# Graph network: normalised edge and node features, segment sums, message updates

A Trainium2 kernel in raw Bass, and a series of changes to it. Each change is traced through the code, then its result is given.

The kernel walks a list of ticks, each of kind SRC, DST or DENSE, and every engine runs its own `step` over them at fixed offsets, partly unrolled and partly in `Fori` bodies of four ticks. Per tick X is loaded or gathered, the vector engine takes statistics and runs a sixteen-step chain for the reciprocal root, the scalar engine applies activations into W and H1, and Pool adds BT, multiplies by GM and, for DST ticks, forms ZH. The tensor engine makes the neighbour sums, the hidden layer in PS[1], the aggregate in PS[3], and the transposes and dense update in PS[0] and PS[2]. Buffers rotate by two or four. Order between engines comes from counting semaphores; inside the steps most awaited values come from `t.at`, which derives them from the tick number.

## The inputs

The reference program's inputs, by name, type and shape:

~~~text
x: float32 [50000, 128]
src: int32 [12500]
dst: int32 [12500]
edge_attr_128: float32 [12500, 128]
L0_gnn_W1: float32 [128, 512]
L0_gnn_b1: float32 [512]
L0_gnn_W2: float32 [512, 128]
L0_gnn_b2: float32 [128]
L0_gnn_gamma: float32 [128]
L0_gnn_beta: float32 [128]
L1_gnn_mw1: float32 [256, 128]
L1_gnn_mb1: float32 [128]
L1_gnn_uw1: float32 [256, 128]
L1_gnn_ub1: float32 [128]
L1_gnn_uw2: float32 [128, 128]
L1_gnn_ub2: float32 [128]
~~~

## The kernel

This version passes the check below. Parts that the changes do not touch are left out, as marked.

~~~python
from contextlib import ExitStack
import concourse.bass as bass
from concourse import mybir
F32 = mybir.dt.float32
I32 = mybir.dt.int32
BF16 = mybir.dt.bfloat16
ALU = mybir.AluOpType
ACT = mybir.ActivationFunctionType
AX_X = mybir.AxisListType.X
P = 128
G = 7
GR = G * P
BODY = 4
EPS = 1e-5
FAR = 1 << 17
MAGIC = 1597463007.0
CHAIN = 16
SRC, DST, DENSE = "src", "dst", "dense"
def plan(n_edge_groups, n_dense_groups):
    first = [SRC, DENSE] * n_edge_groups
    gap = [DENSE] * 4
    second = [DST, DENSE] * n_edge_groups
# ... lines 23 to 35 left out
    def __init__(self, s, body=None, bodies=1):
        self.s, self.body, self.bodies = s, body, bodies
    def at(self, f, back=0):
        q = self.s - back
        if self.body is None:
            return f(q)
        step = f(q + BODY) - f(q)
        assert f(q + (self.bodies - 1) * BODY) == f(q) + (self.bodies - 1) * step
        return f(q) + (self.body * step if step else 0)
def gnn_program(nc, x, e, src_t, dst_t, prev_t, keys, after, ident, edge_no, w1, b1, w2, b2, gamma, beta,
                mw1, mb1, uw1, ub1, uw2, ub2, out):
    N, D = x.shape
    NT = src_t.shape[1]
    NE = NT * P
    NG = NT // G
    HID = w1.shape[1]
    HC = HID // P
    ND = -(-N // GR)
    assert D == P and NT % G == 0 and NG % 2 == 0
    kinds, loops, src_span = plan(NG, ND)
    NQ = len(kinds)
    MEET = src_span + 1
    TICKS = NQ + 8
    def is_kind(q, *which):
        return 0 <= q < NQ and kinds[q] in which
    def exists(q):
        return 0 <= q < NQ
    def count(q, *which):
        return sum(k in which for k in kinds[:max(q + 1, 0)])
    def number(q):
        return count(q, kinds[q]) - 1
    def x_loads(q):
        return sum(16 for i in range(q % 4, q + 1, 4) if kinds[i] == DENSE)
    def x_gathers(q):
        return 16 * G * ((count(q, SRC, DST) - 1) // 2 + 1)
    def wait_x(eng, t, x_loaded, x_gathered, back=0):
        q = t.s - back
        if kinds[q] == DENSE:
            eng.wait_ge(x_loaded[q % 4], t.at(x_loads, back))
        else:
            eng.wait_ge(x_gathered[(count(q, SRC, DST) - 1) % 2], t.at(x_gathers, back))
    def ring(q, each=16):
        return (number(q) // 2 + 1) * each
    def stores(q, *which):
        return sum(16 for i in range(q % 2, min(q + 1, NQ), 2) if kinds[i] in which)
    def dense_row(q):
        n = number(q)
        return 0 if n == 0 else N - GR * (ND - n)
    def run(eng, step, first, ticks, loops, meets={}):
        s = first
        for lo, hi in [*loops, (ticks, ticks)]:
            for s in range(s, lo):
                if s in meets:
                    meets[s]()
                step(Tick(s))
            if hi > lo:
                with eng.Fori(0, (hi - lo) // BODY) as body:
                    for u in range(BODY):
                        step(Tick(lo + u, body, (hi - lo) // BODY))
            s = hi
    ctx = ExitStack()
    with ctx:
        def sb(name, shape, dt=F32):
            return ctx.enter_context(nc.sbuf_tensor(name, shape, dt))
        def sem(name):
            return ctx.enter_context(nc.semaphore(name))
        def sems(name, n):
            return [sem(f"{name}_{i}") for i in range(n)]
        def tiles(name, n):
            return [sb(f"{name}_{i}", [P, G, D]) for i in range(n)]
        v_d = nc.dram_tensor("v_scratch", (NE + P, D), F32).ap()
        m_d = nc.dram_tensor("msg_scratch", (NE + P, D), F32).ap()
        fix_d = nc.dram_tensor("sum_scratch", (NE, D), F32).ap()
        hs_d = nc.dram_tensor("h1_src_scratch", (NE, D), F32).ap()
        hd_d = nc.dram_tensor("h1_dst_scratch", (NE, D), F32).ap()
        zd_d = nc.dram_tensor("x1_h1_dst_scratch", (NE, D), F32).ap()
        slot_d = nc.dram_tensor("slot_of_node_scratch", (N, 1), I32).ap()
        X = tiles("x_in", 4)
        XB = tiles("x_beta", 4)
        W = tiles("work", 4)
        Z = tiles("x1", 4)
        H1 = tiles("h1", 2)
        ZH = tiles("x1_h1", 2)
        Y = tiles("y", 2)
        HT = tiles("h1T", 2)
        S1 = tiles("silu", 2)
        E = tiles("e_in", 2)
        V = tiles("v", 2)
        VG = [sb(f"v_window_{i}", [P, G + 1, D]) for i in range(2)]
        KR = [sb(f"key_row_{i}", [P, GR], I32) for i in range(2)]
        EQ = sb("equal", [P, G + 1, 2 * P])
        KC = sb("key_col_group", [P, G + 1])
        UT = sb("uT", [P, GR])
        HD = sb("hidden", [P, HC, GR])
        IX = [sb(f"gather_index_{i}", [P, G], I32) for i in range(2)]
        MX = [sb(f"map_index_{i}", [P, G], I32) for i in range(2)]
        MV = [sb(f"map_value_{i}", [P, G], I32) for i in range(2)]
        ST = [sb(f"stats_{i}", [P, 3, G, 6]) for i in range(2)]
        RS = [sb(f"rstd_{i}", [P, 3, G]) for i in range(2)]
        NB = [sb(f"minus_mean_rstd_{i}", [P, 3, G]) for i in range(2)]
        CS = sb("chain", [P, 8, 3, G])
# ... lines 137 to 139 left out
        RB = sb("relu_b1", [P, HC, P])
        CR = sb("c_row", [P, D])
        GM = sb("gamma_row", [P, D])
        BT = sb("beta_row", [P, D])
        MW = sb("MW1", [P, 2, D])
        UW = sb("UW1", [P, 2, D])
        U2 = sb("UW2", [P, D])
        UB = sb("UB1", [P, 1])
        ID = sb("ident", [P, P])
        BR = sb("bias_rows", [3, 3, D])
        BS = sb("bias_rest", [3, 3, 3, D])
        BH = sb("bias_high", [3, 3, 3, D], BF16)
        B3 = sb("bias_parts", [3, 3, 4, D], BF16)
        ONE3 = sb("ones3", [3, P], BF16)
        ONES = sb("ones", [P, P])
        SRCI = sb("src_index", [P, NT], I32)
        DSTI = sb("dst_key", [P, NT + 1], I32)
        PRVI = sb("prev_key", [P, NT], I32)
        ENO = sb("edge_number", [P, NT], I32)
        KCF = sb("key_col", [P, NT + 1])
        PKF = sb("prev_key_f", [P, NT])
        ENF = sb("edge_number_f", [P, NT])
        LEAD = sb("leader", [P, NT])
        DGI = sb("dst_gather_index", [P, NT], I32)
        LIX = sb("leader_index", [P, NT], I32)
        SLOT = sb("slot_of_src", [P, NT], I32)
        BAD = sb("bad", [P, 4])
        FST = sb("first_of_key", [P, NT])
        FM = sb("first_in_chunk", [P, 1])
        AFT = sb("edges_to_the_end", [P, NT])
        ZERO = sb("zeros", [3, 512], BF16)
        SINK = sb("sink", [1, 1])
        BADI = sb("bad_i", [1, 1], I32)
        FARI = sb("far", [80, N // 80], I32)
        PS = [ctx.enter_context(nc.psum_tensor(f"ps{i}", [P, 1024], F32)) for i in range(4)]
        HALVES = ((0, 512), (512, GR))
        def flat(t):
            return t[:].rearrange("p t d -> p (t d)")
        def each(row):
            return row[:].unsqueeze(1).broadcast_to([P, G, D])
        def edge_rows(d, row, n=G):
            return d[bass.ds(row, n * P), :].rearrange("(t p) d -> p t d", p=P)
        def node_rows(d, row):
            return d[bass.ds(row, GR), :].rearrange("(p t) d -> p t d", t=G)
# ... lines 184 to 200 left out
        sums_done = sems("sums_done", 2)
        sums_moved = sems("sums_moved", 2)
        x_loaded = sems("x_loaded", 4)
        x_gathered = sems("x_gathered", 2)
        x_beta = sem("x_beta_done")
        h_done = sem("h_done")
        g_done = sem("g_done")
        n_done = sem("n_done")
        mul_done = sem("mul_done")
        z_done = sem("z_done")
        st_done = sem("st_done")
        chain_done = sem("chain_done")
        h1_done = sem("h1_done")
        zh_done = sem("zh_done")
        e_loaded = sems("e_loaded", 2)
        v_done = sem("v_done")
        v_stored = sems("v_stored", 2)
        window_loaded = sems("window_loaded", 2)
        kc_done = sem("kc_done")
# ... lines 220 to 264 left out
        def equal_tiles(dve, row):
            for j in range(G + 1):
                lo, hi = max(j - 1, 0) * P, min(j + 1, G) * P
                at = P if j == 0 else 0
                ins = dve.tensor_scalar(EQ[:, j, at:at + hi - lo], row[:, lo:hi], KC[:, j:j + 1], None, ALU.is_equal)
            return ins
        def neighbour_sums(pe, ps, rows):
            for u in range(G):
                own = u * P, (u + 1) * P
                pe.matmul(ps[:, own[0]:own[1]], rows[:, u, :], EQ[:, u, P:2 * P],
                          start=(u * P % 512 == 0), stop=False, skip_group_check=True)
                ins = pe.matmul(ps[:, own[0]:own[1]], rows[:, u + 1, :], EQ[:, u + 1, 0:P],
                                start=False, stop=True, skip_group_check=True)
            return ins
        def bias(pe, ps, which):
            for lo, hi in HALVES:
                pe.matmul(ps[:, lo:hi], ONE3[:], B3[:, which].rearrange("k t d -> k (t d)")[:, 0:hi - lo],
                          start=True, stop=False, skip_group_check=True)
        def take_waits(pool):
            pool.tensor_tensor(SINK[:], ONES[0:1, 0:1], ONES[0:1, 0:1], ALU.mult)
        EDGE_TICKS = NG + 3
        edge_loops = [(4, 4 + (NG - 4) // BODY * BODY)]
        def group(t, back=0):
            return t.at(lambda q: q, back), 0 <= t.s - back < NG
# ... lines 289 to 308 left out
        def messages_pool(pool, last_edge):
            pool.wait_ge(h1_stored[0], stores(NQ, SRC, DST))
            pool.wait_ge(slot_kept, NG)
            def step(t):
# ... lines 313 to 328 left out
        def messages_pe(pe):
            pe.wait_ge(ht_done, ND)
            pe.wait_ge(hid_act, HC * NG)
            pe.wait_ge(silu_done, ND)
            pe.wait_ge(y_done, ND)
            pe.wait_ge(g_done, NQ)
            def step(t):
# ... lines 336 to 364 left out
        def messages_act(act):
            act.wait_ge(u_done, ND)
            for k in range(2):
                act.wait_ge(y_stored[k], 16 * (ND // 2))
            def step(t):
                s = t.s
                i, there = group(t)
                if there:
                    act.wait_ge(mt_done, i + 1)
                    if s >= 2:
                        act.wait_ge(mm_done, i - 1)
                    act.copy(flat(HT[s % 2]), PS[0][:, 0:GR]).then_inc(mh_done, 1)
                i, there = group(t, 2)
                if there:
                    act.wait_ge(mm_done, i + 1)
                    if s >= 4:
                        act.wait_ge(msg_stored[s % 2], t.at(lambda q: 16 * (q // 2), 2))
                    act.activation(flat(Y[s % 2]), PS[2 + s % 2][:, 0:GR], ACT.Silu).then_inc(msg_done, 1)
            run(act, step, 0, EDGE_TICKS, edge_loops)
        def messages_vector(dve):
            dve.wait_ge(y_mm, ND)
            def step(t):
                s = t.s
                i, there = group(t)
                if there:
                    dve.wait_ge(mt_done, i + 1)
                    if s >= 2:
                        dve.wait_ge(mm_done, i - 1)
                    dve.tensor_copy(flat(S1[s % 2]), PS[1][:, 0:GR]).then_inc(me_done, 1)
            run(dve, step, 0, EDGE_TICKS, edge_loops)
        def update_sync(sp):
            sp.wait_ge(seg_done, NG)
            sp.wait_ge(eq_done, NG)
            sp.wait_ge(h1_done, NQ)
# ... lines 399 to 413 left out
        def update_vector(dve):
            def step(t):
                s = t.s
                i, there = group(t)
                if there:
# ... lines 419 to 428 left out
                    if s >= 2:
                        dve.wait_ge(um_done, i - 1)
                    dve.tensor_copy(flat(HT[k]), PS[1][:, 0:GR]).then_inc(uh_done, 1)
                i, there = group(t, 2)
                if there:
# ... lines 434 to 436 left out
                    if s >= 4:
                        dve.wait_ge(scattered[k], t.at(lambda q: 16 * G * (q // 2), 2))
                    dve.tensor_tensor(flat(Y[k]), PS[3][:, 0:GR], flat(Z[(s - 2) % 4]), ALU.add).then_inc(uy_done, 1)
            run(dve, step, 0, EDGE_TICKS, edge_loops)
        def update_act(act):
            def step(t):
                s = t.s
                i, there = group(t)
                if there:
                    k = s % 2
                    act.wait_ge(us_done, i + 1)
                    if s >= 2:
                        act.wait_ge(um_done, i - 1)
                    act.copy(flat(W[k]), PS[0][:, 0:GR]).then_inc(ua_done, 1)
                i, there = group(t, 1)
                if there:
# ... lines 453 to 499 left out
        def update_pool(pool, last_node):
            for k in range(2):
                pool.wait_ge(y_stored[k], 16 * (ND // 2))
                pool.wait_ge(over[k], 16 * G * (NG // 2))
            def step(t):
# ... lines 505 to 522 left out
        def flagged(eng):
            return eng.value_load(BADI[0:1, 0:1])
        SETS = 1 + NT
        def leaders_sync(sp):
            sp.wait_ge(flag_ready, 1)
            with sp.If(flagged(sp)):
                with sp.Fori(0, NG) as c:
                    sp.wait_ge(first_done, c * (3 * NT) + 1)
                    sp.dma_start(KR[0][:], keys[bass.ds(c * GR, GR)].partition_broadcast(P)).then_inc(first_in, 16)
                    sp.dma_start(UT[:], after[bass.ds(c * GR, GR)].partition_broadcast(P)).then_inc(first_in, 16)
        def leaders_vector(dve):
            product = flat(EQ)[:, 0:GR]
            with dve.If(flagged(dve)):
                dve.memset(FST[:], 0.0).then_inc(first_done, 1)
                dve.wait_ge(first_done, 1)
                with dve.Fori(0, NG) as c:
                    with dve.Fori(0, NT) as i:
# ... lines 540 to 543 left out
                        dve.scalar_tensor_tensor(out=product, in0=KR[0][:], scalar=KC[:, 0:1], in1=UT[:],
                                                 op0=ALU.is_equal, op1=ALU.mult).then_inc(first_done, 1)
                        dve.wait_ge(first_done, n + 1)
                        dve.tensor_reduce(out=FM[:], in_=product, axis=AX_X, op=ALU.max).then_inc(first_done, 1)
                        dve.wait_ge(first_done, n + 2)
                        dve.tensor_tensor(FST[:, bass.ds(i, 1)], FST[:, bass.ds(i, 1)], FM[:], ALU.max).then_inc(first_done, 1)
                        dve.wait_ge(first_done, n + 3)
                dve.tensor_scalar(AFT[:], ENO[:], -1.0, float(NE), ALU.mult, ALU.add).then_inc(first_ends, 1)
                dve.wait_ge(first_ends, 1)
                dve.tensor_tensor(LEAD[:], AFT[:], FST[:], ALU.is_equal).then_inc(first_ends, 1)
# ... lines 554 to 585 left out
        def sums_vector(dve, layer):
            with dve.If(flagged(dve)):
                with dve.Fori(0, NG) as i:
                    with dve.Fori(0, NG) as j:
                        dve.wait_ge(targets[layer], i * 32 + 16)
                        dve.wait_ge(sums_mm[layer], i * SETS + j * G + 1)
                        dve.tensor_copy(KC[:], KCF[:, bass.ds(j * G, G + 1)]).then_inc(sums_key[layer], 1)
                        dve.wait_ge(sums_key[layer], i * (NG + 1) + j + 1)
                        for v in range(G):
                            dve.wait_ge(sums_mm[layer], i * SETS + j * G + v + 1)
                            dve.tensor_scalar(HD[:, 0, :], KR[0][:], KC[:, v:v + 1], None,
                                              ALU.is_equal).then_inc(sums_equal[layer], 1)
                    dve.wait_ge(sums_mm[layer], (i + 1) * SETS)
                    dve.wait_ge(sums_equal[layer], (i + 1) * NT)
                    dve.tensor_copy(KC[:, 0:G], LEAD[:, bass.ds(i * G, G)]).then_inc(sums_key[layer], 1)
                    dve.wait_ge(sums_key[layer], (i + 1) * (NG + 1))
                    for u in range(G):
                        ins = dve.tensor_scalar(V[0][:, u, :], PS[1][:, u * P:(u + 1) * P], KC[:, u:u + 1], None, ALU.mult)
                    ins.then_inc(sums_done[layer], 1)
                dve.wait_ge(sums_done[layer], NG)
        def setup_vector(dve):
            done = [0]
            def then(ins):
                done[0] += 1
                ins.then_inc(prep, 1)
                dve.wait_ge(prep, done[0])
# ... lines 612 to 645 left out
            then(dve.tensor_scalar(tmp3, LEAD[:], -float(FAR), float(FAR), ALU.mult, ALU.add))
            dve.tensor_tensor(LIX[:], tmp3, KCF[:, 0:NT], ALU.add).then_inc(ready, 1)
        SETUP_STEPS = 13
        block = ctx.enter_context(nc.Block())
        CONSTS = [(W1[:], w1), (W2[:], w2.rearrange("(c p) d -> p c d", p=P)),
# ... lines 651 to 656 left out
        TABLES = [(DSTI[:], dst_t), (PRVI[:], prev_t), (SRCI[:], src_t), (ENO[:], edge_no)]
        @block.sync
        def _(sp):
# ... lines 660 to 667 left out
            def step(t):
                s = t.s
                if is_kind(s + 3, DENSE):
                    if s >= 1:
                        sp.wait_ge(h_done, t.at(lambda q: q + 1, 1))
                        sp.wait_ge(x_beta, t.at(lambda q: q + 1, 1))
                    sp.dma_start(X[(s + 3) % 4][:], node_rows(x, t.at(dense_row, -3))).then_inc(x_loaded[(s + 3) % 4], 16)
                if is_kind(s + 3, SRC):
                    n = number(s + 3)
# ... lines 677 to 679 left out
                if is_kind(s + 3, DST):
                    n = number(s + 3)
                    if n >= 2:
                        sp.wait_ge(seg_done, t.at(lambda q: number(q) - 1, -3))
                    row = t.at(lambda q: number(q) * GR, -3)
                    sp.dma_start(VG[n % 2][:], edge_rows(v_d, row, G + 1)).then_inc(window_loaded[n % 2], 16)
# ... lines 686 to 690 left out
                if is_kind(s - 5, SRC, DST):
                    sp.wait_ge(h1_done, t.at(lambda q: q + 1, 5))
                    to = hs_d if kinds[s - 5] == SRC else hd_d
                    sp.dma_start(edge_rows(to, t.at(lambda q: number(q) * GR, 5)), H1[(s - 5) % 2][:]).then_inc(h1_stored[(s - 5) % 2], 16)
                if is_kind(s - 6, DST):
                    n = number(s - 6)
                    sp.wait_ge(zh_done, t.at(lambda q: number(q) + 1, 6))
                    sp.dma_start(edge_rows(zd_d, t.at(lambda q: number(q) * GR, 6)), ZH[n % 2][:]).then_inc(zh_stored[n % 2], 16)
                if is_kind(s - 8, DENSE):
                    n = number(s - 8)
                    sp.wait_ge(y_done, t.at(lambda q: number(q) + 1, 8))
                    if n == 1:
                        sp.wait_ge(y_stored[0], 16)
                    sp.dma_start(node_rows(out, t.at(dense_row, 8)), Y[n % 2][:]).then_inc(y_stored[n % 2], 16)
            def meet():
                for n in range(2):
                    sp.wait_ge(v_stored[n], 16 * (NG // 2))
                sp.wait_ge(slots_cleared, 48)
                sums_sync(sp, 0)
            run(sp, step, -3, TICKS + 1, loops, {0: lambda: leaders_sync(sp), MEET: meet})
            for n in range(2):
                sp.wait_ge(y_stored[n], 16 * (ND // 2))
            sp.wait_ge(h1_stored[0], stores(NQ, SRC, DST))
            for n in range(2):
                sp.wait_ge(zh_stored[n], 16 * (NG // 2))
            messages_sync(sp)
            sp.wait_ge(seg_done, NG)
            sp.wait_ge(eq_done, NG)
            sums_sync(sp, 1)
            update_sync(sp)
        @block.gpsimd
        def _(pool):
# ... lines 723 to 730 left out
            last_node = pool.to_reg(N - 1)
            last_edge = pool.to_reg(NE - 1)
            def step(t):
                s = t.s
                if exists(s - 1):
                    wait_x(pool, t, x_loaded, x_gathered, 1)
                    if s >= 5:
                        pool.wait_ge(z_done, t.at(lambda q: q - 3, 1))
                    pool.tensor_tensor(XB[(s - 1) % 4][:], X[(s - 1) % 4][:], each(BT), ALU.add).then_inc(x_beta, 1)
                if exists(s - 3):
                    pool.wait_ge(n_done, t.at(lambda q: q + 1, 3))
                    pool.tensor_tensor(W[(s - 3) % 4][:], W[(s - 3) % 4][:], each(GM), ALU.mult).then_inc(mul_done, 1)
                if is_kind(s + 3, SRC, DST):
                    n = count(s + 3, SRC, DST) - 1
                    index = SRCI if kinds[s + 3] == SRC else DGI
                    pool.tensor_copy(IX[n % 2][:], index[:, bass.ds(t.at(lambda q: number(q) * G, -3), G)]).then_inc(index_done, 1)
                    if s >= 1:
                        pool.wait_ge(h_done, t.at(lambda q: q + 1, 1))
                        pool.wait_ge(x_beta, t.at(lambda q: q + 1, 1))
                    pool.wait_ge(index_done, t.at(lambda q: count(q, SRC, DST), -3))
                    take_waits(pool)
                    for u in range(G):
                        pool.indirect_dma_start(
                            out=X[(s + 3) % 4][:, u, :], out_offset=None, in_=x,
                            in_offset=bass.IndirectOffsetOnAxis(ap=IX[n % 2][:, u:u + 1], axis=0),
                            bounds_check=last_node, oob_is_err=False).then_inc(x_gathered[n % 2], 16)
                if is_kind(s - 5, DST):
                    n = number(s - 5)
                    pool.wait_ge(h1_done, t.at(lambda q: q + 1, 5))
                    if n >= 2:
                        pool.wait_ge(zh_stored[n % 2], t.at(lambda q: ring(q) - 16, 5))
                    pool.tensor_tensor(ZH[n % 2][:], Z[(s - 5) % 4][:], H1[(s - 5) % 2][:], ALU.add).then_inc(zh_done, 1)
                if is_kind(s, SRC):
                    n = number(s)
                    if s == 0:
                        pool.wait_ge(slots_cleared, 48)
                    if n >= 2:
                        pool.wait_ge(slots_set[n % 2], t.at(lambda q: ring(q, 16 * G) - 16 * G))
                    pool.tensor_copy(MX[n % 2][:], LIX[:, bass.ds(t.at(lambda q: number(q) * G), G)]).then_inc(map_index_done, 1)
                    pool.tensor_copy(MV[n % 2][:], ENO[:, bass.ds(t.at(lambda q: number(q) * G), G)]).then_inc(map_index_done, 1)
                    pool.wait_ge(map_index_done, t.at(lambda q: 2 * count(q, SRC)))
# ... lines 772 to 792 left out
                if is_kind(s - 1, DST):
                    n = number(s - 1)
                    pool.wait_ge(slots_got[n % 2], t.at(lambda q: ring(q, 16 * G), 1))
                    pool.tensor_copy(SLOT[:, bass.ds(t.at(lambda q: number(q) * G, 1), G)], MV[n % 2][:]).then_inc(slot_kept, 1)
            run(pool, step, -3, TICKS, loops)
# ... lines 798 to 800 left out
        def _(act):
            act.wait_ge(ready, 1)
            def step(t):
                s = t.s
                if 0 <= s < NQ + 4:
                    act.wait_ge(chain_done, t.at(lambda q: CHAIN * (q + 1)))
                    rs, nb = RS[s % 2], NB[s % 2]
                if exists(s):
                    if s >= 4:
                        act.wait_ge(z_done, t.at(lambda q: q - 3))
                    for u in range(G):
                        ins = act.activation(W[s % 4][:, u, :], X[s % 4][:, u, :], ACT.Relu,
                                             bias=nb[:, 0, u:u + 1], scale=rs[:, 0, u:u + 1])
                    ins.then_inc(h_done, 1)
                if exists(s - 2):
                    act.wait_ge(g_done, t.at(lambda q: q + 1, 2))
                    for u in range(G):
                        ins = act.activation(W[(s - 2) % 4][:, u, :], W[(s - 2) % 4][:, u, :], ACT.Identity,
                                             bias=nb[:, 1, u:u + 1], scale=rs[:, 1, u:u + 1])
                    ins.then_inc(n_done, 1)
                def hidden(c, back):
                    act.wait_ge(hid_mm, t.at(lambda q: number(q) * HC + c + 1, back))
                    if number(s - back) >= 1:
                        act.wait_ge(agg_mm, t.at(lambda q: (number(q) - 1) * HC + c + 1, back))
                    act.activation(HD[:, c, :], PS[1][:, 0:GR], ACT.Relu, bias=B1[:, c:c + 1], scale=1.0).then_inc(hid_act, 1)
                if is_kind(s + 1, DST):
                    hidden(2, -1)
                if is_kind(s - 5, DENSE):
                    n = number(s - 5)
                    act.wait_ge(u_done, t.at(lambda q: number(q) + 1, 5))
                    if n >= 2:
                        act.wait_ge(y_mm, t.at(lambda q: number(q) - 1, 5))
                    act.activation(flat(S1[n % 2]), PS[0][:, 0:GR], ACT.Silu, bias=UB[:, 0:1], scale=1.0).then_inc(silu_done, 1)
                if is_kind(s + 2, DST):
                    act.wait_ge(seg_done, t.at(lambda q: number(q) + 1, -2))
                    if number(s + 2) >= 1:
                        act.wait_ge(hid_mm, t.at(lambda q: number(q) * HC, -2))
                    act.copy(UT[:], PS[1][:, 0:GR]).then_inc(ut_done, 1)
                    hidden(0, -2)
                if is_kind(s + 1, DST):
                    hidden(3, -1)
                if exists(s - 4):
                    q = s - 4
                    act.wait_ge(z_done, t.at(lambda q: q + 1, 4))
                    if is_kind(q - 2, DST):
                        act.wait_ge(zh_done, t.at(lambda q: number(q) + 1, 6))
                    if is_kind(q - 2, DENSE):
                        act.wait_ge(y_mm, t.at(lambda q: number(q) + 1, 6))
                    if is_kind(q - 2, SRC, DST):
                        act.wait_ge(h1_stored[q % 2], t.at(lambda q: stores(q, SRC, DST), 6))
                    for u in range(G):
                        ins = act.activation(H1[q % 2][:, u, :], Z[q % 4][:, u, :], ACT.Relu,
# ... lines 853 to 860 left out
        def _(pe):
# ... lines 862 to 868 left out
            def step(t):
                s = t.s
                def hidden(c, back):
                    if c == 0:
                        pe.wait_ge(ut_done, t.at(lambda q: number(q) + 1, back))
                    else:
                        pe.wait_ge(hid_act, t.at(lambda q: number(q) * HC + c, back))
                    for lo, hi in HALVES:
                        ins = pe.matmul(PS[1][:, lo:hi], W1[:, c * P:(c + 1) * P], UT[:, lo:hi], start=True, stop=True)
                    ins.then_inc(hid_mm, 1)
                def aggregate(c, back):
                    if c == 0:
                        if number(s - back) >= 1:
                            pe.wait_ge(g_done, t.at(lambda q: q - 1, back))
                        bias(pe, PS[3], 0)
                    pe.wait_ge(hid_act, t.at(lambda q: number(q) * HC + c + 1, back))
                    for u in range(G):
                        ins = pe.matmul(PS[3][:, u * P:(u + 1) * P], HD[:, c, u * P:(u + 1) * P], W2[:, c, :],
                                        start=False, stop=(c == HC - 1), skip_group_check=True)
                    ins.then_inc(agg_mm, 1)
                if is_kind(s + 1, DST):
                    hidden(2, -1)
                if is_kind(s - 6, DENSE):
                    n = number(s - 6)
                    if n >= 1:
                        pe.wait_ge(y_done, t.at(lambda q: number(q), 6))
                    bias(pe, PS[2], 2)
                    for rows in (Z[(s - 6) % 4], H1[(s - 6) % 2]):
                        for lo, hi in HALVES:
                            pe.matmul(PS[2][:, lo:hi], ID[:], flat(rows)[:, lo:hi], start=False, stop=False,
                                      skip_group_check=True)
                    pe.wait_ge(silu_done, t.at(lambda q: number(q) + 1, 6))
                    for u in range(G):
                        ins = pe.matmul(PS[2][:, u * P:(u + 1) * P], S1[n % 2][:, u, :], U2[:],
                                        start=False, stop=True, skip_group_check=True)
                    ins.then_inc(y_mm, 1)
                if is_kind(s, DST):
                    aggregate(2, 0)
                if is_kind(s - 5, DENSE):
                    pe.wait_ge(h1_done, t.at(lambda q: q + 1, 5))
                    if number(s - 5) >= 1:
                        pe.wait_ge(silu_done, t.at(lambda q: number(q), 5))
                    for u in range(G):
                        ins = pe.transpose(PS[0][:, u * P:(u + 1) * P], H1[(s - 5) % 2][:, u, :], ID[:])
                    ins.then_inc(t_done, 1)
                if is_kind(s + 1, DST):
                    hidden(3, -1)
                if is_kind(s, DST):
                    aggregate(3, 0)
                if is_kind(s - 5, DENSE):
                    pe.wait_ge(ht_done, t.at(lambda q: number(q) + 1, 5))
                    for lo, hi in HALVES:
                        ins = pe.matmul(PS[0][:, lo:hi], UW[:, 0, :], flat(HT[number(s - 5) % 2])[:, lo:hi], start=True, stop=True)
                    ins.then_inc(u_done, 1)
                if is_kind(s + 1, DST):
                    aggregate(0, -1)
                    aggregate(1, -1)
                if is_kind(s + 2, DST):
                    n = number(s + 2)
                    pe.wait_ge(window_loaded[n % 2], t.at(lambda q: ring(q, 32), -2))
                    pe.wait_ge(eq_done, t.at(lambda q: number(q) + 1, -2))
                    if n >= 1:
                        pe.wait_ge(hid_act, t.at(lambda q: number(q) * HC, -2))
                    neighbour_sums(pe, PS[1], VG[n % 2]).then_inc(seg_done, 1)
                    hidden(0, -2)
                    hidden(1, -2)
# ... lines 935 to 941 left out
        def _(dve):
            setup_vector(dve)
            def chain(t, k):
                s = t.s
                if not 0 <= s - 1 < NQ + 4:
                    return
                st, rs, nb = ST[(s - 1) % 2], RS[(s - 1) % 2], NB[(s - 1) % 2]
                total, diff, m2, sq, var, r, a, b = (CS[:, i] for i in range(8))
                need = {0: 0, 1: 0, 2: 0, 3: 2, 4: 4, 5: 5}.get(k, k)
                if need:
                    dve.wait_ge(chain_done, t.at(lambda q: CHAIN * q + need, 1))
                if k == 0:
                    if s >= 2:
                        dve.wait_ge(chain_done, t.at(lambda q: CHAIN * q, 1))
                    dve.wait_ge(st_done, t.at(lambda q: q + 1, 1))
                    if s >= 3:
                        last = 7 if exists(s - 7) else 5 if exists(s - 5) else 3
                        dve.wait_ge({7: h1_done, 5: n_done, 3: h_done}[last], t.at(lambda q: q + 1, last))
                if k == 0:
                    ins = dve.tensor_tensor(total, st[:, :, :, 1], st[:, :, :, 4], ALU.add)
                elif k == 1:
                    ins = dve.tensor_tensor(diff, st[:, :, :, 1], st[:, :, :, 4], ALU.subtract)
                elif k == 2:
                    ins = dve.scalar_tensor_tensor(out=m2, in0=st[:, :, :, 2], scalar=EPS * D, in1=st[:, :, :, 5],
                                                   op0=ALU.add, op1=ALU.add)
                elif k == 3:
                    ins = dve.scalar_tensor_tensor(out=sq, in0=diff, scalar=0.25, in1=diff, op0=ALU.mult, op1=ALU.mult)
                elif k == 4:
                    ins = dve.scalar_tensor_tensor(out=var, in0=m2, scalar=1.0 / D, in1=sq, op0=ALU.mult, op1=ALU.add)
                elif k == 5:
                    ins = dve.tensor_scalar(r.bitcast(I32), var.bitcast(I32), -0.5, MAGIC, ALU.mult, ALU.add)
                elif k < 15:
                    if k % 3 == 0:
                        ins = dve.tensor_tensor(a, r, r, ALU.mult)
                    elif k % 3 == 1:
                        ins = dve.scalar_tensor_tensor(out=b, in0=var, scalar=-0.5, in1=a, op0=ALU.mult, op1=ALU.mult)
                    else:
                        ins = dve.scalar_tensor_tensor(out=rs[:] if k == 14 else r, in0=b, scalar=1.5, in1=r,
                                                       op0=ALU.add, op1=ALU.mult)
                else:
                    ins = dve.scalar_tensor_tensor(out=nb[:], in0=total, scalar=-0.5, in1=rs[:], op0=ALU.mult, op1=ALU.mult)
                ins.then_inc(chain_done, 1)
            def step(t):
                s = t.s
                stats = None
                chain(t, 0)
                chain(t, 1)
                chain(t, 2)
                if exists(s):
                    wait_x(dve, t, x_loaded, x_gathered)
                for u in range(G):
                    if exists(s):
                        stats = dve.bn_stats(ST[s % 2][:, 0, u, :], X[s % 4][:, u, :])
                    chain(t, 3 + u)
                if exists(s - 2):
                    w = W[(s - 2) % 4]
                    dve.wait_ge(h_done, t.at(lambda q: q + 1, 2))
                    if is_kind(s - 2, SRC):
                        n = number(s - 2)
                        dve.wait_ge(e_loaded[n % 2], t.at(ring, 2))
                        if n >= 2:
                            dve.wait_ge(v_stored[n % 2], t.at(lambda q: ring(q) - 16, 2))
                        dve.tensor_tensor(V[n % 2][:], w[:], E[n % 2][:], ALU.add).then_inc(v_done, 1)
                    if is_kind(s - 2, DST):
                        dve.wait_ge(agg_mm, t.at(lambda q: (number(q) + 1) * HC, 2))
                        dve.tensor_tensor(flat(w), flat(w), PS[3][:, 0:GR], ALU.add).then_inc(g_done, 1)
                    else:
                        dve.tensor_tensor(w[:], w[:], each(CR), ALU.add).then_inc(g_done, 1)
                chain(t, 10)
                chain(t, 11)
                if exists(s - 2):
                    dve.wait_ge(g_done, t.at(lambda q: q + 1, 2))
                for u in range(G):
                    if exists(s - 2):
                        stats = dve.bn_stats(ST[s % 2][:, 1, u, :], W[(s - 2) % 4][:, u, :])
                    if u < 4:
                        chain(t, 12 + u)
                    if u == 4 and exists(s - 4):
                        dve.wait_ge(mul_done, t.at(lambda q: q + 1, 4))
                        dve.wait_ge(x_beta, t.at(lambda q: q + 1, 4))
                        if s >= 8:
                            dve.wait_ge(h1_done, t.at(lambda q: q + 1, 8))
                            if is_kind(s - 8, DST):
                                dve.wait_ge(zh_done, t.at(lambda q: number(q) + 1, 8))
                            if is_kind(s - 8, DENSE):
                                dve.wait_ge(y_mm, t.at(lambda q: number(q) + 1, 8))
                        dve.tensor_tensor(Z[s % 4][:], W[s % 4][:], XB[s % 4][:], ALU.add).then_inc(z_done, 1)
                if exists(s - 4):
                    dve.wait_ge(z_done, t.at(lambda q: q + 1, 4))
                    for u in range(G):
                        stats = dve.bn_stats(ST[s % 2][:, 2, u, :], Z[s % 4][:, u, :])
                if stats is not None:
                    stats.then_inc(st_done, 1)
                if is_kind(s + 2, DST):
                    n = number(s + 2)
                    dve.tensor_copy(KC[:], KCF[:, bass.ds(t.at(lambda q: number(q) * G, -2), G + 1)]).then_inc(kc_done, 1)
                    dve.wait_ge(window_loaded[n % 2], t.at(lambda q: ring(q, 32), -2))
                    if n >= 1:
                        dve.wait_ge(seg_done, t.at(lambda q: number(q), -2))
                    dve.wait_ge(kc_done, t.at(lambda q: number(q) + 1, -2))
                    ins = equal_tiles(dve, KR[n % 2])
                    ins.then_inc(eq_done, 1)
                if is_kind(s - 7, DENSE):
                    n = number(s - 7)
                    dve.wait_ge(y_mm, t.at(lambda q: number(q) + 1, 7))
                    if n >= 2:
                        dve.wait_ge(y_stored[n % 2], t.at(lambda q: ring(q) - 16, 7))
                    dve.tensor_copy(flat(Y[n % 2]), PS[2][:, 0:GR]).then_inc(y_done, 1)
                if is_kind(s - 6, DENSE):
                    n = number(s - 6)
                    dve.wait_ge(t_done, t.at(lambda q: number(q) + 1, 6))
                    if n >= 2:
                        dve.wait_ge(u_done, t.at(lambda q: number(q) - 1, 6))
                    dve.tensor_copy(flat(HT[n % 2]), PS[0][:, 0:GR]).then_inc(ht_done, 1)
            run(dve, step, -1, TICKS, loops, {MEET + 1: lambda: sums_vector(dve, 0)})
            messages_vector(dve)
            dve.wait_ge(agg_mm, HC * NG)
            sums_vector(dve, 1)
            update_vector(dve)
def kernel(x, src, dst, edge_attr_128, L0_gnn_W1, L0_gnn_b1, L0_gnn_W2, L0_gnn_b2, L0_gnn_gamma, L0_gnn_beta,
           L1_gnn_mw1, L1_gnn_mb1, L1_gnn_uw1, L1_gnn_ub1, L1_gnn_uw2, L1_gnn_ub2):
    import numpy as np
    import concourse.bacc as bacc
    from concourse.bass_utils import run_bass_kernel_spmd
# ... lines 1066 to 1076 left out
    def by_tile(a):
        return np.ascontiguousarray(a.reshape(-1, P).T)
# ... lines 1079 to 1086 left out
    aps = [nc.dram_tensor(k, a.shape, mybir.dt.from_np(a.dtype), kind="ExternalInput").ap() for k, a in arrays.items()]
    out = nc.dram_tensor("out", (n, d), F32, kind="ExternalOutput").ap()
# ... lines 1089 to 1092 left out
~~~

## The check

Each version is built for the chip and then run in the instruction-level simulator with its race detector on. The run must end, and the outputs must be finite and agree with the reference within bounds. A version can fail by a data race (a PSUM bank conflict among them), a semaphore race, a deadlock, NaN or inf, wrong values, a read of memory that it has not written, or a refusal by the build. The simulator fills memory that was never written with NaN and refuses most reads of bytes that still belong to an earlier tile.

## Change 1, to the kernel above

~~~diff
--- before.py
+++ after.py
@@ -78,6 +78,10 @@
         return (number(q) // 2 + 1) * each
     def stores(q, *which):
         return sum(16 for i in range(q % 2, min(q + 1, NQ), 2) if kinds[i] in which)
+    def mul_on_pool(q):
+        return kinds[q] == DENSE
+    def pool_muls(q):
+        return sum(mul_on_pool(i) for i in range(q + 1))
     def dense_row(q):
         n = number(q)
         return 0 if n == 0 else N - GR * (ND - n)
@@ -207,6 +211,7 @@
         g_done = sem("g_done")
         n_done = sem("n_done")
         mul_done = sem("mul_done")
+        dve_mul_done = sem("dve_mul_done")
         z_done = sem("z_done")
         st_done = sem("st_done")
         chain_done = sem("chain_done")
@@ -737,7 +742,7 @@
                     if s >= 5:
                         pool.wait_ge(z_done, t.at(lambda q: q - 3, 1))
                     pool.tensor_tensor(XB[(s - 1) % 4][:], X[(s - 1) % 4][:], each(BT), ALU.add).then_inc(x_beta, 1)
-                if exists(s - 3):
+                if exists(s - 3) and mul_on_pool(s - 3):
                     pool.wait_ge(n_done, t.at(lambda q: q + 1, 3))
                     pool.tensor_tensor(W[(s - 3) % 4][:], W[(s - 3) % 4][:], each(GM), ALU.mult).then_inc(mul_done, 1)
                 if is_kind(s + 3, SRC, DST):
@@ -1008,6 +1013,9 @@
                     else:
                         dve.tensor_tensor(w[:], w[:], each(CR), ALU.add).then_inc(g_done, 1)
                 chain(t, 10)
+                if exists(s - 4) and not mul_on_pool(s - 4):
+                    dve.wait_ge(n_done, t.at(lambda q: q + 1, 4))
+                    dve.tensor_tensor(W[s % 4][:], W[s % 4][:], each(GM), ALU.mult).then_inc(dve_mul_done, 1)
                 chain(t, 11)
                 if exists(s - 2):
                     dve.wait_ge(g_done, t.at(lambda q: q + 1, 2))
@@ -1017,7 +1025,10 @@
                     if u < 4:
                         chain(t, 12 + u)
                     if u == 4 and exists(s - 4):
-                        dve.wait_ge(mul_done, t.at(lambda q: q + 1, 4))
+                        if mul_on_pool(s - 4):
+                            dve.wait_ge(mul_done, t.at(pool_muls, 4))
+                        else:
+                            dve.wait_ge(dve_mul_done, t.at(lambda q: q + 1 - pool_muls(q), 4))
                         dve.wait_ge(x_beta, t.at(lambda q: q + 1, 4))
                         if s >= 8:
                             dve.wait_ge(h1_done, t.at(lambda q: q + 1, 8))
~~~

The multiplication of W by GM stays on Pool for dense ticks and moves to the vector engine, under the new semaphore dve_mul_done, for all others. Two things are to be checked: whether the vector engine's new wait on n_done depends on nothing later in its own queue, and whether the pool_muls counts awaited before the add into Z match the increments of mul_done and dve_mul_done.

At vector step s, `dve.wait_ge(n_done, t.at(lambda q: q + 1, 4))` asks for s - 3, the Identity activations of tick s - 4. The scalar engine issues them in its step s - 2, which opens on chain_done 16(s - 1). `chain` in vector step s - 1 handles index s - 2 and ends at exactly that count. The g_done of tick s - 4 and the z_done of tick s - 6, also needed there, come from vector step s - 2. What now follows the wait, chain(t, 11) to chain step 15, has index s - 1 and serves scalar step s - 1. The wait needs nothing behind it.

`pool_muls(q)` counts DENSE ticks in 0..q, and Pool adds one to mul_done for each, in tick order. The vector engine adds one to dve_mul_done for each other tick, and `q + 1 - pool_muls(q)` counts those. In SRC, DENSE, SRC, DENSE, tick 3 awaits mul_done 2 and tick 2 awaits dve_mul_done 2, each its own product. The Trainium skill (VectorE: DVE Perf Modes) says that the gap after a vector op does not make a same-engine read after write safe and that a semaphore does; this wait supplies one before the add into Z.

Verdict: it passes the check.

Result: the version passed the check.

## Change 2, to the kernel above

~~~diff
--- before.py
+++ after.py
@@ -987,12 +987,6 @@
                 chain(t, 0)
                 chain(t, 1)
                 chain(t, 2)
-                if exists(s):
-                    wait_x(dve, t, x_loaded, x_gathered)
-                for u in range(G):
-                    if exists(s):
-                        stats = dve.bn_stats(ST[s % 2][:, 0, u, :], X[s % 4][:, u, :])
-                    chain(t, 3 + u)
                 if exists(s - 2):
                     w = W[(s - 2) % 4]
                     dve.wait_ge(h_done, t.at(lambda q: q + 1, 2))
@@ -1007,6 +1001,12 @@
                         dve.tensor_tensor(flat(w), flat(w), PS[3][:, 0:GR], ALU.add).then_inc(g_done, 1)
                     else:
                         dve.tensor_tensor(w[:], w[:], each(CR), ALU.add).then_inc(g_done, 1)
+                if exists(s):
+                    wait_x(dve, t, x_loaded, x_gathered)
+                for u in range(G):
+                    if exists(s):
+                        stats = dve.bn_stats(ST[s % 2][:, 0, u, :], X[s % 4][:, u, :])
+                    chain(t, 3 + u)
                 chain(t, 10)
                 chain(t, 11)
                 if exists(s - 2):
@@ -1047,11 +1047,11 @@
                     if n >= 2:
                         dve.wait_ge(y_stored[n % 2], t.at(lambda q: ring(q) - 16, 7))
                     dve.tensor_copy(flat(Y[n % 2]), PS[2][:, 0:GR]).then_inc(y_done, 1)
-                if is_kind(s - 6, DENSE):
-                    n = number(s - 6)
-                    dve.wait_ge(t_done, t.at(lambda q: number(q) + 1, 6))
+                if is_kind(s - 5, DENSE):
+                    n = number(s - 5)
+                    dve.wait_ge(t_done, t.at(lambda q: number(q) + 1, 5))
                     if n >= 2:
-                        dve.wait_ge(u_done, t.at(lambda q: number(q) - 1, 6))
+                        dve.wait_ge(u_done, t.at(lambda q: number(q) - 1, 5))
                     dve.tensor_copy(flat(HT[n % 2]), PS[0][:, 0:GR]).then_inc(ht_done, 1)
             run(dve, step, -1, TICKS, loops, {MEET + 1: lambda: sums_vector(dve, 0)})
             messages_vector(dve)
~~~

On the vector engine, the g_done additions move ahead of the bn_stats over X with chain steps 3 to 9, and the copy into HT runs one tick earlier. Two things are to be checked: whether the waits now ahead of those chain steps need nothing that the steps produce, and whether t_done for the group at s - 5 can arrive without later vector work.

At vector step s the moved additions wait for h_done of tick s - 2, written in scalar step s - 2 behind chain_done 16(s - 1), a count completed in vector step s - 1. For a DST tick, the last agg_mm comes from aggregate(3, 0) in tensor step s - 2, fed by hidden(3, -1) of scalar step s - 3. For a SRC tick, e_loaded and v_stored count the E of tick s - 2 and the V two groups earlier. Chain steps 3 to 9 of this step have index s - 1 and open scalar step s - 1, so none of these waits needs them.

The transposes of the group at s - 5 stand in tensor step s and wait for its h1_done, from scalar step s - 1 behind chain_done 16s. Vector step s reaches 16s at chain step 15, ahead of the HT block. If tick s - 6 is DENSE, the tensor engine first needs the previous group's y_done, whose copy is also ahead of the HT block, and a silu_done fed by the HT copy of vector step s - 1. HT[n % 2] is rewritten only after u_done reaches n - 1, which includes group n - 2.

Verdict: it passes the check.

Result: the version passed the check.

## Change 3, on top of change 2

~~~diff
--- before.py
+++ after.py
@@ -902,6 +902,8 @@
                         ins = pe.matmul(PS[2][:, u * P:(u + 1) * P], S1[n % 2][:, u, :], U2[:],
                                         start=False, stop=True, skip_group_check=True)
                     ins.then_inc(y_mm, 1)
+                if is_kind(s + 1, DST):
+                    hidden(3, -1)
                 if is_kind(s, DST):
                     aggregate(2, 0)
                 if is_kind(s - 5, DENSE):
~~~

A further call of hidden(3, -1) is placed before aggregate(2, 0) on the tensor engine, and the existing call after the transposes stays. Two things are to be checked: whether hid_mm rises by exactly HC per destination group, as every wait on it assumes, and whether no matmul writes PS[1] while the scalar engine's hidden(3, -1) may be reading it.

Each call of the tensor engine's `hidden` ends with `ins.then_inc(hid_mm, 1)`. In the version it starts from, a destination group has the calls c = 0, 1, 2, 3, so hid_mm rises by four, the HC in `number(q) * HC + c + 1`. The added call makes five. The second group's scalar hidden(0, -2) asks for 5, which the first group has by then already supplied.

The collision comes sooner, in group 0. The added hidden(3, -1) waits for hid_act >= 3, writes both halves of PS[1] and brings hid_mm to 4. The scalar engine's hidden(3, -1) waits for exactly hid_mm >= 4 and begins to read `PS[1][:, 0:GR]`. Later in the same tensor step the older call waits once more for hid_act >= 3, which is already true; only the end of the scalar read would make it 4.

Transposes between the two calls, where the step has them, wait on h1_done and silu_done, not on that read. The second set of matmuls therefore writes PS[1] with nothing ordering it against the scalar engine's read of the same banks.

Verdict: it fails with a data race.

Result: the version failed with a data race.

~~~text
PsumBankConflict: PSUM bank conflict (core 0): Activation READ(ps1) and the earlier PE WRITE(ps1) both use PSUM bank 2, partitions 0-31, and nothing orders them: the earlier instruction is PE instruction #315 and engine Activation is only synchronized with PE instructions through #314. Two engines may not access one 2048-byte PSUM bank within the same 32-partition quadrant at the same time, reads included and whether or not their bytes overlap (here partitions 0-127 on PE and 0-127 on Activation): the bank is one single-ported RAM per partition and the hardware does not arbitrate. On trn2 the NEFF runs to completion and NRT reports TRAINIUM_NC_ERROR_TYPE_PSUM_COLLISION (NRT_EXEC_COMPLETED_WITH_ERR, code 1004), a colliding read can return corrupted data and a colliding Activation or DVE write is mostly dropped; measured for every pairing of a PE write, an Activation read or write and a DVE read or write in one block, clean across quadrants and across banks. Order the two with a semaphore wait, or put them on different banks. (neuron-cc's scheduler fences such pairs, in a pass concourse does not run; Tile serializes the accesses to each PSUM bank.)
[cut]
~~~
